# A change to a kernel

A Trainium2 kernel in raw Bass for eight cores. Each change is traced through the code before it is run; then its result is given, and at the end why.

## The inputs

The reference program's inputs, by name, type and shape, before any split over the cores:

~~~text
x: float32 [2, 512, 512]
ctx_2048: float32 [2, 1024, 512]
pos_BxS2: int32 [2, 1024]
itok_BxS_4096_4607: int32 [2, 512]
L0_xattn_Wq: float32 [2048, 512]
L0_xattn_Wk: float32 [512, 512]
L0_xattn_Wv: float32 [512, 512]
L0_xattn_Wo: float32 [512, 2048]
L0_xattn_q_norm_w: float32 [128]
L0_xattn_k_norm_w: float32 [128]
L0_ffn_gate_w: float32 [8, 512]
L0_ffn_w1: float32 [8, 352, 512]
L0_ffn_w2: float32 [8, 512, 352]
L0_ffn_w3: float32 [8, 352, 512]
L0_ffn_sw1: float32 [352, 512]
L0_ffn_sw2: float32 [512, 352]
L0_ffn_sw3: float32 [352, 512]
L0_ffn_expert_bias: float32 [8]
~~~

## The kernel

This version passes the check below. Parts that the changes do not touch are left out, as marked.

~~~python
from contextlib import ExitStack
import numpy as np
from concourse import mybir
F32, F32R, BF16, I32 = mybir.dt.float32, mybir.dt.float32r, mybir.dt.bfloat16, mybir.dt.int32
ACT, ALU, AX = mybir.ActivationFunctionType, mybir.AluOpType, mybir.AxisListType
CORES = 8
P = 128
B, S, D = 2, 512, 512
CTX = 1024
H, KVH, HD = 16, 4, 128
REP = H // KVH
DC = D // P
XB, CB = S // P, CTX // P
KT = XB + CB
KEYS = CTX + S
CHUNK = 512
KC = KEYS // CHUNK
# ... lines 18 to 21 left out
E, TOP_K, F = 8, 2, 352
NF = -(-F // P)
FP = NF * P
W_EXP = 2 * DC * FP + NF * D
EARLY, LATE = KT + HALF + 2 * HD, P + DC * E + E + E * E
OWN = 3
# ... lines 28 to 36 stand in the diff
    ("q", 3), ("k", 10), ("k", 11), ("v", 9), ("v", 10), ("v", 11),
]
UNIT = {}
for _p in PROJ:
# ... lines 41 to 46 stand in the diff
assert len(FIRST_MAXIMA) == NMAX
X_FREE = 8
STEPS = KVH * KT
MAXIMA_IN = (6, 0, 2, 0, 1, 1, 2, 0, 0, 0, 1, 2, 1, 2, 2, 0, 1, 2, 1, 0, 1, 0, 0, 2, 2, 2, 2, 0, 1, 1, 1, 0, 0, 0, 0, 0)
SHIFT_AT = (8, 19, 31)
LATER_MAXIMA = [(g, k) for g in range(1, KVH) for k in range(NMAX)]
MAXIMA = {s: LATER_MAXIMA[sum(MAXIMA_IN[:s]):sum(MAXIMA_IN[:s + 1])] for s in range(len(MAXIMA_IN))}
assert sum(MAXIMA_IN) == len(LATER_MAXIMA)
RING = 3
# ... lines 56 to 68 left out
VEC_STEPS = tuple(g * KT + kt for g in range(KVH) for kt in VEC_SHIFT[g])
# ... lines 70 to 73 left out
def two_pi_parts():
    left, parts = 2 * np.pi, []
    for _ in range(3):
        e = np.floor(np.log2(left)) - 7
        part = np.floor(left / 2.0 ** e) * 2.0 ** e
# ... lines 79 to 92 left out
def build(nc, x, ctxt, early, wk, wv, wq, wo, late, wexp, sw13, sw2, out):
    with ExitStack() as top:
        def sem(name):
            return top.enter_context(nc.semaphore(name))
        def sb(name, shape, dt=F32):
            return top.enter_context(nc.sbuf_tensor(name, shape, dt))
        def overlaid(name, shape):
            with nc.sbuf_tensor(name + "_plain", shape, F32) as plain:
# ... lines 101 to 104 left out
        KV_G = 4 * KEYS
        kv_plain, kv, kv_16 = overlaid("kv", [P, KVH, KV_G])
# ... lines 107 to 109 left out
        xres = sb("xres", [P, D])
        first = sb("first", [P, EARLY])
# ... lines 112 to 115 left out
        idt = second[:, 0:P]
        gatew = second[:, P:P + DC * E].rearrange("p (c e) -> p c e", c=DC)
        ebias = second[:, P + DC * E:P + DC * E + E]
        earlier = second[:, P + DC * E + E:LATE].rearrange("p (a b) -> p a b", a=E)
# ... lines 120 to 143 left out
        def part(at, n, dt=F32):
            if dt == BF16:
                return work_16[:, 2 * at:2 * (at + n)]
# ... lines 147 to 153 stand in the diff
        kn = part(at, 2 * 512).rearrange("p (j d) -> p j d", j=2)
        at += 1024
        sq = part(at, REP * HD)
        at += REP * HD
        A_EXPERT_END = at
        kc, ks = [part(at + 1024 * a, 1024).rearrange("p (j d) -> p j d", j=2) for a in range(2)]
        at += 2048
        cos = part(at, KT * HALF).rearrange("p (t d) -> p t d", t=KT)
        at += KT * HALF
        sin = part(at, KT * HALF).rearrange("p (t d) -> p t d", t=KT)
        at += KT * HALF
        tabs = part(at, 3 * 2 * HD).rearrange("p (j a d) -> p j a d", j=3, a=2)
        at += 6 * HD
        nw = part(at, 2 * HD).rearrange("p (k d) -> p k d", k=2)
        at += 2 * HD
        xring = part(at, 2 * D).rearrange("p (j d) -> p j d", j=2)
        at += 2 * D
        assert at <= WORK
# ... lines 172 to 177 stand in the diff
        at += RING * 512
        ph = part(at, RING * 512, F32R).rearrange("p (j k) -> p j k", j=RING)
        at += RING * 512
        pl = part(at, RING * 512, F32R).rearrange("p (j k) -> p j k", j=RING)
        at += RING * 512
        wos = part(at, 2 * REP * D).rearrange("p (j h d) -> p j h d", j=2, h=REP)
        at += 2 * REP * D
        diagm = part(at, 2 * 512, F32R).rearrange("p (j k) -> p j k", j=2)
        xt_split = diagm.rearrange("p j (c k) -> p j c k", c=DC)
        at += 1024
        acc = part(at, 2 * 512).rearrange("p (j k) -> p j k", j=2)
        hs_split = part(at, 2 * FP, F32R).rearrange("p (j k) -> p j k", j=2)
# ... lines 190 to 232 left out
        banks = top.enter_context(nc.psum_tensor("banks", [P, 8, 512], F32))
        ps_p, ps_t, ps_x = [banks[:, j] for j in (0, 1, 4, 5)], [banks[:, j] for j in (2, 3)], banks[:, 6]
# ... lines 235 to 241 left out
        first_loaded, second_loaded = sem("first_loaded"), sem("second_loaded")
        wk_loaded = [sem(f"wk_loaded{c}") for c in range(DC)]
        wv_loaded = [sem(f"wv_loaded{c}") for c in range(DC)]
        wq_loaded = [sem(f"wq_loaded{j}") for j in range(2)]
        c_loaded = [sem(f"c_loaded{j}") for j in range(2)]
        x_loaded = [sem(f"x_loaded{j}") for j in range(XB)]
        wo_loaded = [sem(f"wo_loaded{j}") for j in range(2)]
        sw_loaded = sem("sw_loaded")
        expert_loaded = [sem(f"expert_loaded{e}") for e in range(E)]
        stored = sem("stored")
        pos_f, ang_step, half_ready, sin_ready, sin_squared, cos_ready = (
            sem("pos_f"), sem("ang_step"), sem("half_ready"), sem("sin_ready"), sem("sin_squared"), sem("cos_ready"))
# ... lines 254 to 265 stand in the diff
        s_mm, p_done, ph_done, pl_done, pv_mm = sem("s_mm"), sem("p_done"), sem("ph_done"), sem("pl_done"), sem("pv_mm")
        acc_done, sums_mm, inv_done = sem("acc_done"), sem("sums_mm"), sem("inv_done")
        part_sums, acc_begun = sem("part_sums"), sem("acc_begun")
        max_spread, max_copied, lowered = sem("max_spread"), sem("max_copied"), sem("lowered")
        sw_high_done, sw_low_done = sem("sw_high_done"), sem("sw_low_done")
        xt_high_done, xt_low_done = sem("xt_high_done"), sem("xt_low_done")
        hs_turned, hs_high_done, hs_low_done = sem("hs_turned"), sem("hs_high_done"), sem("hs_low_done")
        o_copied, out_mm = sem("o_copied"), sem("out_mm")
        x_added, xt_turned, xt_copied, gated, scored = (
            sem("x_added"), sem("xt_turned"), sem("xt_copied"), sem("gated"), sem("scored"))
        scores_scaled, hs_padded = sem("scores_scaled"), sem("hs_padded")
# ... lines 277 to 299 left out
        def bank(kind, i):
            return ps_p[PROJ.index((kind, i)) % len(ps_p)]
        def table(kind, i):
            return tabs[:, 2 if kind == "q" else i % 2]
        def tables_made(kind, i):
            return OWN + 2 if kind == "q" else i + 1 + (i > OWN)
        with nc.Block() as block:
            @block.sync
            def _(sp):
                def load_c(j):
                    if j >= 2:
# ... lines 311 to 340 stand in the diff
                load_wq(2)
                load_c(6)
                load_c(7)
                load_wq(3)
                sp.wait_ge(x_turned, 2)
                sp.dma_start(xring[:, 1], x[:, 3]).then_inc(x_loaded[3], 16)
                sp.wait_ge(v_mm, KT)
                for g in range(2):
                    sp.dma_start(wos[:, g], wo[g]).then_inc(wo_loaded[g], 16)
                sp.wait_ge(unit_turned, NU)
                sp.wait_ge(squared, REP * NU)
                sp.wait_ge(x_turned, XB)
                sp.dma_start(sws[:, :, :, :], sw13).then_inc(sw_loaded, 16)
                sp.dma_start(sw2s[:, :, :], sw2).then_inc(sw_loaded, 16)
                for g in range(2, KVH):
                    sp.wait_ge(out_mm, REP * (g - 1))
                    sp.dma_start(wos[:, g % 2], wo[g]).then_inc(wo_loaded[g % 2], 16)
                for j, cols in enumerate(HALVES):
                    sp.wait_ge(y_added, j + 2)
                    sp.dma_start(out[:, cols], xres[:, cols]).then_inc(stored, 16)
                sp.wait_ge(stored, 16 * len(HALVES))
            @block.tensor
# ... lines 363 to 388 stand in the diff
                        mm.then_inc(v_mm if kind == "v" else unit_mm, 1)
                def first_keys():
                    weights = wkv[:, 0]
                    for c in range(DC):
                        for i in range(2):
                            idle(ps_p[-1], FILLS[c][i])
                            pe.wait_ge(st_high, i + 1)
                            pe.wait_ge(w_high, c + 1)
                            pe.matmul(bank("k", i), st[:, SLOT[i], 0, c], weights[:, 0, c], start=(c == 0), stop=False)
                            pe.wait_ge(st_low, i + 1)
                            pe.matmul(bank("k", i), st[:, SLOT[i], 1, c], weights[:, 0, c], start=False, stop=False)
                        idle(ps_p[-1], FILLS[c][2])
                        pe.wait_ge(w_low, c + 1)
                        for i in range(2):
                            mm = pe.matmul(bank("k", i), st[:, SLOT[i], 0, c], weights[:, 1, c],
# ... lines 404 to 406 left out
                def first_values():
                    weights = wkv[:, 1]
                    pe.wait_ge(st_low, 1)
                    for c in range(DC):
                        pe.wait_ge(w_high, DC + c + 1)
                        pe.matmul(bank("v", 0), st[:, SLOT[0], 0, c], weights[:, 0, c], start=(c == 0), stop=False)
                        pe.matmul(bank("v", 0), st[:, SLOT[0], 1, c], weights[:, 0, c], start=False, stop=False)
                        pe.wait_ge(wv_low[c % 2], c // 2 + 1)
                        mm = pe.matmul(bank("v", 0), st[:, SLOT[0], 0, c], weights[:, 1, c],
                                       start=False, stop=(c == DC - 1))
                    mm.then_inc(v_mm, 1)
                def turn(kind, i):
                    u = UNIT[kind, i]
                    if u == 0:
# ... lines 421 to 434 stand in the diff
                        pe.wait_ge(second_loaded, 16)
# ... lines 436 to 441 stand in the diff
                    mm.then_inc(x_turned, 1)
                def maxima(g, k):
                    j = NMAX * g + k
                    (first, last), heads = max_part(g, k)
                    pe.wait_ge(k_high, max(UNIT["k", last - 1], UNIT["q", g]) + 1)
                    if j == X_FREE:
                        pe.wait_ge(st_low, KT)
                    elif j:
                        pe.wait_ge(max_done, j if j < X_FREE else j - 1)
                    n = (last - first) * P
                    for h in range(*heads):
                        at = (h - heads[0]) * n
                        mm = pe.matmul(ps_m[max_bank(j)][:, at:at + n], q[:, g, 0, h * P:(h + 1) * P],
                                       kh[:, g, first * P:last * P], start=True, stop=True)
                    mm.then_inc(max_mm, 1)
                def scores(s):
# ... lines 458 to 473 left out
                    mm = pe.matmul(ps_s[s % RING], kh[:, g, keys], q[:, g, 1], start=False, stop=s in VEC_STEPS)
# ... lines 475 to 602 left out
                def up(r, weights, moving):
                    if r >= 2:
                        pe.wait_ge(h_done, r - 1)
                    for k in range(2):
                        ps = (ps_1, ps_3)[k][r % 2]
                        for f in range(NF):
                            cols = slice(f * P, (f + 1) * P)
                            for c in range(DC):
                                mm = pe.matmul(ps[:, cols], weights[:, k, c, cols], moving[:, c],
                                               start=(c == 0), stop=(c == DC - 1))
                    mm.then_inc(up_mm, 1)
                def shared_up(k, chunks):
                    pe.wait_ge(sw_low_done, SW_PIECES)
                    ps = (ps_1, ps_3)[k][0][:, 0:F]
                    for c in chunks:
# ... lines 618 to 620 left out
                        mm = pe.matmul(ps, xt_split[:, 1, c], sw_high[:, k, c, 0:F], start=False, stop=(c == DC - 1))
                    if (k, c) == (1, DC - 1):
                        mm.then_inc(up_mm, 1)
                def turn_hidden():
                    pe.wait_ge(h_done, 1)
                    pe.wait_ge(hs_padded, 1)
                    for f in range(NF):
                        cols = slice(f * P, (f + 1) * P)
                        mm = pe.transpose(ps_h[:, cols], hs[:, cols], idt[:, :])
# ... lines 630 to 638 left out
                def down(r, hidden, weights):
                    pe.wait_ge(h_done, r + 1)
                    last = r == E
                    for cols, ps in zip(HALVES, ps_last) if last else ((slice(0, D), ps_y),):
                        for f in range(NF):
                            mm = pe.matmul(ps[:, 0:cols.stop - cols.start], hidden[:, f * P:(f + 1) * P],
# ... lines 645 to 675 left out
                expert_down(E - 1)
            @block.scalar
            def _(act):
# ... lines 679 to 689 stand in the diff
                    else:
                        j = C_TILES.index(i)
                        act.wait_ge(c_loaded[j % 2], 16 * (j // 2 + 1))
                        src = craw[:, j % 2]
                    copy(st[:, SLOT[i], 0], src).then_inc(st_high, 1)
                def key_weights_high(c):
                    act.wait_ge(wk_loaded[c], 16)
                    copy(wkv[:, 0, 0, c], wraw[0][:, c]).then_inc(w_high, 1)
# ... lines 698 to 708 stand in the diff
                    act.activation(turns[:, tiles], ang[:, tiles], ACT.Sin, scale=0.5).then_inc(half_ready, 1)
                    act.activation(sin[:, tiles], ang[:, tiles], ACT.Sin).then_inc(sin_ready, 1)
                def squares(kind, i):
                    u = UNIT[kind, i]
                    act.wait_ge(unit_mm, u + 1)
# ... lines 714 to 717 left out
                    for h in range(REP):
                        cols = slice(h * HD, (h + 1) * HD)
                        act.activation(sq[:, cols], bank(kind, i)[:, cols], ACT.Square, scale=float(HD) ** -0.5,
                                       accum_out=ss[:, u % 2, h:h + 1]).then_inc(squared, 1)
                def normed(kind, i):
                    u = UNIT[kind, i]
                    act.wait_ge(rms_done, u + 1)
                    if u >= 2:
                        act.wait_ge(rot_done, u - 1)
                        act.wait_ge(direct_done, u - 1)
                    for h in range(REP):
                        cols = slice(h * HD, (h + 1) * HD)
                        act.activation(kn[:, u % 2, cols], bank(kind, i)[:, cols], ACT.Copy,
# ... lines 731 to 739 stand in the diff
                    act.wait_ge(unit_turned, u + 1)
                    if (kind, i) == ("q", 1):
                        act.wait_ge(cos_ready, len(ANGLE_PARTS))
                        act.wait_ge(sin_ready, len(ANGLE_PARTS))
                    if (kind, i) == ("q", KVH - 1):
                        act.wait_ge(st_low, C_TILES[-1] + 1)
                    copy(tile_of(kind, i)[0], per_head(ps_t[u % 2])).then_inc(k_high, 1)
                act.wait_ge(made, 2)
                act.activation(warm[:, 0:1], ones[:, 0:1], ACT.Sin)
                for step, *what in (
# ... lines 750 to 776 stand in the diff
                act.activation(warm[:, :], ones[:, 0:1], ACT.Exp)
                for s in range(STEPS):
                    g, kt = divmod(s, KT)
                    if s in VEC_STEPS:
                        act.wait_ge(lowered, VEC_STEPS.index(s) + 1)
# ... lines 782 to 807 left out
                    if (g and kt == 0) or s == STEPS - 1:
                        done = g if kt == 0 else KVH
# ... lines 810 to 842 left out
            def _(pool):
                def rsqrt(m):
# ... lines 845 to 848 left out
                def tables(i, j, k):
                    for a, src in ((0, cos), (1, sin)):
                        last = pool.tensor_tensor(
# ... lines 852 to 855 left out
                def key_tables(i):
# ... lines 857 to 864 left out
                def query_tables():
                    tables(OWN, 2, 1)
                def rms(kind, i):
# ... lines 868 to 874 left out
                def direct(kind, i):
                    u = UNIT[kind, i]
# ... lines 877 to 880 left out
                    pool.tensor_tensor(per_head(kc[:, u % 2]), per_head(kn[:, u % 2]),
                                       table(kind, i)[:, 0:1, :].broadcast_to([P, REP, HD]), ALU.mult)\
                        .then_inc(direct_done, 1)
                def value_weights_low(c):
# ... lines 885 to 894 stand in the diff
                pool.memset(ones[:, :], 1.0).then_inc(made, 1)
                pool.wait_ge(made, 2)
                pool.tensor_scalar(minus[:, :], ones[:, :], -1.0, None, ALU.mult).then_inc(made, 1)
                pool.wait_ge(first_loaded, 16)
                pool.tensor_scalar(nw[:, :, 0:HALF], normw[:, :, HALF:HD], -1.0, None, ALU.mult).then_inc(nw_rot, 1)
                pool.tensor_copy(nw[:, :, HALF:HD], normw[:, :, 0:HALF]).then_inc(nw_rot, 1)
# ... lines 901 to 917 stand in the diff
                pool.wait_ge(rot_done, NU)
                pool.wait_ge(direct_done, NU)
# ... lines 920 to 923 left out
                for s in range(STEPS):
# ... lines 925 to 930 left out
                    if (g, kt) in SW_AT:
                        n = SW_AT[g, kt]
                        plain, high, low = sw_piece(n)
# ... lines 934 to 949 left out
            def _(dve):
                def angles(k, first, last):
# ... lines 952 to 959 left out
                    for step in range(first, last):
                        if step or k:
                            dve.wait_ge(ang_step, ANGLE_STEPS * k + step)
                        if step == 0:
                            done = dve.tensor_tensor(
                                a, posf[:, tiles].rearrange("p (t a) -> p t a", a=1).broadcast_to(shape),
                                invf[:, :].rearrange("p (a d) -> p a d", a=1).broadcast_to(shape), ALU.mult)
                        elif step == 1:
                            done = dve.tensor_scalar(whole, a, 1 / (2 * np.pi), round_up, ALU.mult, ALU.add)
                        elif step == 2:
                            done = dve.tensor_scalar(whole, whole, round_up, None, ALU.subtract)
                        elif step < ANGLE_STEPS - 1:
                            done = dve.scalar_tensor_tensor(out=a, in0=whole, scalar=-two_pi_parts()[step - 3], in1=a,
                                                            op0=ALU.mult, op1=ALU.add)
                        else:
                            limit = float(np.float32(3.1415925))
                            done = dve.tensor_scalar(a, a, limit, -limit, ALU.min, ALU.max)
                        done.then_inc(ang_step, 1)
                def cosines(k):
# ... lines 979 to 983 left out
                def low(i):
                    dve.wait_ge(st_high, i + 1)
                    if i in X_TILES:
                        src = ps_x.rearrange("p (c k) -> p c k", c=DC)
                    else:
                        src = craw[:, C_TILES.index(i) % 2]
                    dve.tensor_tensor(st[:, SLOT[i], 1], src, st[:, SLOT[i], 0].bitcast(F32), ALU.subtract)\
                        .then_inc(st_low, 1)
                def key_weights_low(c):
                    dve.wait_ge(w_high, c + 1)
                    dve.tensor_tensor(wkv[:, 0, 1, c], wraw[0][:, c], wkv[:, 0, 0, c].bitcast(F32), ALU.subtract)\
                        .then_inc(w_low, 1)
                def value_weights_low(c):
# ... lines 997 to 1006 stand in the diff
                    dve.bn_stats(stats[:, m, :], src).then_inc(stat_done, 1)
                    dve.wait_ge(stat_done, m + 1)
                    dve.bn_aggr(mv[:, m, :], stats[:, m, :]).then_inc(mv_done, 1)
                def normalise_x(m):
                    src = xring[:, m % 2] if m else xres[:, :]
# ... lines 1012 to 1014 left out
                    dve.tensor_scalar(dst, src, mv[:, m, 0:1], rstd[:, m:m + 1], ALU.subtract, ALU.mult)\
                        .then_inc(xn_done, 1)
                def rotate(kind, i):
                    u = UNIT[kind, i]
# ... lines 1019 to 1022 left out
                    halves = per_head(kn[:, u % 2]).rearrange("p h (a d) -> p h a d", a=2)
                    dve.tensor_tensor(per_head(ks[:, u % 2]).rearrange("p h (a d) -> p h a d", a=2), halves[:, :, ::-1, :],
                                      table(kind, i)[:, 1:2].rearrange("p h (a d) -> p h a d", a=2)
# ... lines 1026 to 1034 stand in the diff
                def turned_low(kind, i):
                    u = UNIT[kind, i]
                    dve.wait_ge(k_high, u + 1)
                    upper, lower = tile_of(kind, i)
                    dve.tensor_tensor(lower, per_head(ps_t[u % 2]), upper.bitcast(F32), ALU.subtract).then_inc(k_low, 1)
                def maxima(g, k):
                    j = NMAX * g + k
                    (first, last), heads = max_part(g, k)
                    c = (first + 2) // PER_CHUNK if g == 0 and first == 10 else first // PER_CHUNK
                    n, count = (last - first) * P, heads[1] - heads[0]
# ... lines 1045 to 1048 left out
                def shifts(g):
# ... lines 1050 to 1054 left out
                        dve.wait_ge(s_mm, KT * (g - 1))
                    else:
                        dve.wait_ge(unit_mm, NU)
# ... lines 1058 to 1086 stand in the diff
                    dve.wait_ge(out_mm, REP * g + h + 1)
                    dve.wait_ge(inv_done, g + 1)
                    if g or h:
                        dve.wait_ge(x_added, REP * g + h)
                    dve.scalar_tensor_tensor(out=xres[:, :], in0=ps_gr, scalar=inv[:, g % 2, h:h + 1], in1=xres[:, :],
                                             op0=ALU.mult, op1=ALU.add).then_inc(x_added, 1)
# ... lines 1093 to 1241 left out
    for core in range(CORES):
# ... lines 1243 to 1262 left out
~~~

## The check

Each version is built for the chip and then run in the instruction-level simulator with its race detector on. The run must end, and the outputs must be finite and agree with the reference within bounds. A version can fail by a data race, a semaphore race, a deadlock, NaN or inf, wrong values, a read of memory that it has not written, or a refusal by the build. The simulator fills memory that was never written with NaN and refuses most reads of bytes that still belong to an earlier tile.

## Change 1, to the kernel above

~~~diff
--- before.py
+++ after.py
@@ -28,9 +28,8 @@
 X_TILES = (OWN, KT - 3, KT - 2, KT - 1)
 C_TILES = tuple(i for i in range(KT) if i not in X_TILES)
 LAST = KT - 1
-ROTATING = [i for i in range(1, KT) if i not in (OWN, LAST)]
-SLOT = {i: 1 + ROTATING.index(i) % 2 if i in ROTATING else 0 for i in range(KT)}
-BEFORE = {i: max((j for j in range(i) if SLOT[j] == SLOT[i]), default=None) for i in range(KT)}
+SLOTS = 3
+SLOT = {i: i % SLOTS for i in range(KT)}
 PROJ = [
     ("k", 0), ("k", 1), ("v", 0), ("k", 2), ("v", 1), ("k", 3), ("v", 2), ("v", 3), ("v", 4), ("q", 0), ("k", 4),
     ("v", 5), ("k", 5), ("k", 6), ("k", 7), ("v", 6), ("q", 1), ("k", 8), ("v", 7), ("q", 2), ("v", 8), ("k", 9),
@@ -41,6 +40,8 @@
     if _p[0] != "v":
         UNIT[_p] = len(UNIT)
 NU = len(UNIT)
+POOL_JOINS = [u for u in UNIT if u in {("k", 4), ("k", 6)}]
+VECTOR_JOINS = [u for u in UNIT if u not in POOL_JOINS]
 FIRST_MAXIMA = [((0, 4), (h, h + 1)) for h in range(REP)] + [((4, 8), (h, h + 1)) for h in range(REP)] + [
     (tiles, heads) for tiles in ((8, 10), (10, KT)) for heads in ((0, 2), (2, 4))]
 NMAX = KC * REP
@@ -147,7 +148,7 @@
             return (work if dt == F32R else work_plain)[:, at:at + n]
         W = DC * 512
         wkv = part(0, 4 * W, F32R).rearrange("p (k j c d) -> p k j c d", k=2, j=2, c=DC)
-        wqs = part(4 * W, 2 * W, F32R).rearrange("p (j c d) -> p j c d", j=2, c=DC)
+        wqs = part(4 * W, 2 * W).rearrange("p (j c d) -> p j c d", j=2, c=DC)
         at = 6 * W
         st = part(at, 3 * 2 * D, F32R).rearrange("p (s j c k) -> p s j c k", s=3, j=2, c=DC)
         at += 6 * D
@@ -172,6 +173,8 @@
         ang, turns = [q_plain[:, g, :, :].rearrange("p j k -> p (j k)")[:, 0:KT * HALF]
                       .rearrange("p (t d) -> p t d", t=KT) for g in (2, 1)]
         craw = q_plain[:, KVH - 1, :, :].rearrange("p j (c k) -> p j c k", c=DC)
+        x_own = kv_plain[:, :, KEYS + LAST * P:KEYS + KT * P]
+        assert KVH == DC and UNIT["q", KVH - 1] < UNIT["k", LAST]
         wraw = [kv_plain[:, :, k * KEYS + CB * P:(k + 1) * KEYS] for k in (2, 3)]
         at = 0
         p = part(at, RING * 512).rearrange("p (j k) -> p j k", j=RING)
@@ -254,12 +257,12 @@
         made, nw_rot, tabs_done = sem("made"), sem("nw_rot"), sem("tabs_done")
         w_high, w_low, st_high, st_low = sem("w_high"), sem("w_low"), sem("st_high"), sem("st_low")
         wv_low = [sem(f"wv_low{j}") for j in range(2)]
-        wq_low = [sem(f"wq_low{j}") for j in range(2)]
         stat_done, mv_done, vare_done, rstd_done = sem("stat_done"), sem("mv_done"), sem("vare_done"), sem("rstd_done")
         xn_done, x_turned = sem("xn_done"), sem("x_turned")
         unit_mm, v_mm = sem("unit_mm"), sem("v_mm")
         kn_copied, squared, rms_eps, rms_done = sem("kn_copied"), sem("squared"), sem("rms_eps"), sem("rms_done")
-        direct_done, rot_done = sem("direct_done"), sem("rot_done")
+        direct_done, rot_done, own_copied = sem("direct_done"), sem("rot_done"), sem("own_copied")
+        vector_joined, pool_joined = sem("vector_joined"), sem("pool_joined")
         unit_turned, k_high, k_low, v_high, v_low = (
             sem("unit_turned"), sem("k_high"), sem("k_low"), sem("v_high"), sem("v_low"))
         max_mm, max_done, max_joined, diagm_done = sem("max_mm"), sem("max_done"), sem("max_joined"), sem("diagm_done")
@@ -311,30 +314,24 @@
                         sp.wait_ge(st_low, C_TILES[j - 2] + 1)
                     sp.dma_start(craw[:, j % 2], ctxt[j]).then_inc(c_loaded[j % 2], 16)
                 def load_wq(g):
-                    if g < 2:
-                        for done, pieces in ((w_low, DC),) if g == 0 else ((wv_low[0], DC // 2), (wv_low[1], DC // 2)):
-                            sp.wait_ge(done, pieces)
-                    else:
-                        for done in wq_low:
-                            sp.wait_ge(done, DC // 2 * (g - 1))
-                    sp.dma_start(wraw[g % 2], wq[g]).then_inc(wq_loaded[g % 2], 16)
+                    if g >= 2:
+                        sp.wait_ge(unit_mm, UNIT["q", g - 2] + 1)
+                    sp.dma_start(wqs[:, g % 2], wq[g]).then_inc(wq_loaded[g % 2], 16)
                 load_c(0)
-                sp.dma_start(wraw[0][:, 0], wk[:, 0]).then_inc(wk_loaded[0], 16)
                 load_c(1)
-                for c in range(1, DC):
+                for c in range(DC):
                     sp.dma_start(wraw[0][:, c], wk[:, c]).then_inc(wk_loaded[c], 16)
+                sp.dma_start(first[:, :], early).then_inc(first_loaded, 16)
                 load_c(2)
                 for c in range(DC):
                     sp.dma_start(wraw[1][:, c], wv[:, c]).then_inc(wv_loaded[c], 16)
-                    if c == 0:
-                        sp.dma_start(first[:, :], early).then_inc(first_loaded, 16)
+                sp.dma_start(xres[:, :], x[:, 0]).then_inc(x_loaded[0], 16)
                 load_c(3)
-                sp.dma_start(xres[:, :], x[:, 0]).then_inc(x_loaded[0], 16)
                 sp.dma_start(second[:, :], late).then_inc(second_loaded, 16)
                 load_wq(0)
                 sp.dma_start(xring[:, 1], x[:, 1]).then_inc(x_loaded[1], 16)
+                load_c(4)
                 load_wq(1)
-                load_c(4)
                 sp.wait_ge(x_turned, 1)
                 sp.dma_start(xring[:, 0], x[:, 2]).then_inc(x_loaded[2], 16)
                 load_c(5)
@@ -363,26 +360,28 @@
             def _(pe):
                 def project(kind, i, first=0, last=DC):
                     n = PROJ.index((kind, i))
-                    tile = OWN if kind == "q" else i
-                    weights = {"k": wkv[:, 0], "v": wkv[:, 1], "q": wqs}[kind]
                     if n >= len(ps_p) and first == 0:
                         before, j = PROJ[n - len(ps_p)]
                         if before == "v":
                             pe.wait_ge(v_low, j + 1)
                         else:
                             pe.wait_ge(kn_copied, REP * (UNIT[before, j] + 1))
-                    pe.wait_ge(st_high, tile + 1)
+                    ps = bank(kind, i)
                     if kind == "q":
-                        pe.wait_ge(w_high, DC * (3 + i))
-                    ps = bank(kind, i)
-                    high, low = st[:, SLOT[tile], 0], st[:, SLOT[tile], 1]
+                        pe.wait_ge(own_copied, 1)
+                        pe.wait_ge(wq_loaded[i % 2], 16 * (i // 2 + 1))
+                        for c in range(DC):
+                            mm = pe.matmul(ps, x_own[:, c], wqs[:, i % 2, c], start=(c == 0), stop=(c == DC - 1))
+                        mm.then_inc(unit_mm, 1)
+                        return
+                    pe.wait_ge(st_high, i + 1)
+                    weights = wkv[:, 0 if kind == "k" else 1]
+                    high, low = st[:, SLOT[i], 0], st[:, SLOT[i], 1]
                     for c in range(first, last):
                         pe.matmul(ps, high[:, c], weights[:, 0, c], start=(c == 0), stop=False)
                     for c in range(first, last):
-                        if kind == "q":
-                            pe.wait_ge(wq_low[c % 2], DC // 2 * i + c // 2 + 1)
                         pe.matmul(ps, high[:, c], weights[:, 1, c], start=False, stop=False)
-                    pe.wait_ge(st_low, tile + 1)
+                    pe.wait_ge(st_low, i + 1)
                     for c in range(first, last):
                         mm = pe.matmul(ps, low[:, c], weights[:, 0, c], start=False, stop=(c == DC - 1))
                     if last == DC:
@@ -421,14 +420,13 @@
                         pe.wait_ge(second_loaded, 16)
                     if u >= 2:
                         pe.wait_ge(k_low, u - 1)
-                    pe.wait_ge(direct_done, u + 1)
-                    pe.wait_ge(rot_done, u + 1)
+                    if (kind, i) in POOL_JOINS:
+                        pe.wait_ge(pool_joined, POOL_JOINS.index((kind, i)) + 1)
+                    else:
+                        pe.wait_ge(vector_joined, VECTOR_JOINS.index((kind, i)) + 1)
                     for h in range(REP):
                         cols = slice(h * P, (h + 1) * P)
-                        pe.matmul(ps_t[u % 2][:, cols], kc[:, u % 2, cols], idt[:, :], start=True, stop=False,
-                                  is_transpose=True)
-                        mm = pe.matmul(ps_t[u % 2][:, cols], ks[:, u % 2, cols], idt[:, :], start=False, stop=True,
-                                       is_transpose=True)
+                        mm = pe.transpose(ps_t[u % 2][:, cols], kc[:, u % 2, cols], idt[:, :])
                     mm.then_inc(unit_turned, 1)
                 def turn_x(m):
                     if m == 0:
@@ -436,6 +434,8 @@
                     pe.wait_ge(xn_done, m + 1)
                     if m:
                         pe.wait_ge(st_low, X_TILES[m - 1] + 1)
+                    if m == 1:
+                        pe.wait_ge(own_copied, 1)
                     for c in range(DC):
                         cols = slice(c * P, (c + 1) * P)
                         mm = pe.transpose(ps_x[:, cols], xring[:, m % 2, cols], idt[:, :])
@@ -679,11 +679,9 @@
                 def copy(dst, src):
                     return act.activation(dst, src, ACT.Copy)
                 def high(i):
-                    if i == LAST:
-                        act.wait_ge(unit_mm, UNIT["q", KVH - 1] + 1)
-                    elif BEFORE[i] is not None:
-                        act.wait_ge(unit_mm, UNIT["k", BEFORE[i]] + 1)
-                        act.wait_ge(v_mm, BEFORE[i] + 1)
+                    if i >= SLOTS:
+                        act.wait_ge(unit_mm, UNIT["k", i - SLOTS] + 1)
+                        act.wait_ge(v_mm, i - SLOTS + 1)
                     if i in X_TILES:
                         act.wait_ge(x_turned, X_TILES.index(i) + 1)
                         src = ps_x.rearrange("p (c k) -> p c k", c=DC)
@@ -698,11 +696,9 @@
                 def value_weights_high(c):
                     act.wait_ge(wv_loaded[c], 16)
                     copy(wkv[:, 1, 0, c], wraw[1][:, c]).then_inc(w_high, 1)
-                def query_weights_high(g, c):
-                    act.wait_ge(wq_loaded[g % 2], 16 * (g // 2 + 1))
-                    if g:
-                        act.wait_ge(unit_mm, UNIT["q", g - 1] + 1)
-                    copy(wqs[:, 0, c], wraw[g % 2][:, c]).then_inc(w_high, 1)
+                def own_plain():
+                    act.wait_ge(x_turned, 1)
+                    copy(x_own, ps_x.rearrange("p (c k) -> p c k", c=DC)).then_inc(own_copied, 1)
                 def sines(k):
                     tiles = ANGLE_PARTS[k]
                     act.wait_ge(ang_step, ANGLE_STEPS * (k + 1))
@@ -731,9 +727,6 @@
                                        scale=rr[:, u % 2, h:h + 1]).then_inc(kn_copied, 1)
                 def value_high(i):
                     act.wait_ge(v_mm, i + 1)
-                    if i == CB:
-                        for done in wq_low:
-                            act.wait_ge(done, DC // 2 * (KVH - 1))
                     copy(vh[:, :, i * P:(i + 1) * P], per_head(bank("v", i))).then_inc(v_high, 1)
                 def turned_high(kind, i):
                     u = UNIT[kind, i]
@@ -750,27 +743,21 @@
                     (high, 0), (key_weights_high, 0), (key_weights_high, 1), (high, 1), (key_weights_high, 2),
                     (high, 2), (key_weights_high, 3), (value_weights_high, 0), (value_weights_high, 1),
                     (squares, "k", 0), (value_weights_high, 2), (value_weights_high, 3), (sines, 0),
-                    (squares, "k", 1), (normed, "k", 0), (query_weights_high, 0, 0), (value_high, 0),
-                    (squares, "k", 2), (query_weights_high, 0, 1), (normed, "k", 1), (high, 3),
-                    (query_weights_high, 0, 2), (high, 4), (query_weights_high, 0, 3), (value_high, 1),
-                    (normed, "k", 2), (squares, "k", 3), (high, 5), (sines, 1), (turned_high, "k", 0),
-                    (normed, "k", 3), (value_high, 2), (squares, "q", 0), (turned_high, "k", 1), (value_high, 3),
-                    (query_weights_high, 1, 0), (value_high, 4), (query_weights_high, 1, 1),
-                    (query_weights_high, 1, 2), (turned_high, "k", 2), (high, 6), (query_weights_high, 1, 3),
-                    (normed, "q", 0), (squares, "k", 4), (high, 7), (squares, "k", 5), (normed, "k", 4),
-                    (value_high, 5), (squares, "k", 6), (turned_high, "k", 3), (sines, 2), (normed, "k", 5),
-                    (high, 8), (normed, "k", 6), (turned_high, "q", 0), (squares, "k", 7),
-                    (query_weights_high, 2, 0), (query_weights_high, 2, 1), (query_weights_high, 2, 2),
-                    (value_high, 6), (normed, "k", 7), (query_weights_high, 2, 3), (turned_high, "k", 4),
-                    (squares, "q", 1), (turned_high, "k", 5), (squares, "k", 8), (high, 9), (value_high, 7),
-                    (normed, "q", 1), (query_weights_high, 3, 0), (turned_high, "k", 6), (query_weights_high, 3, 1),
-                    (query_weights_high, 3, 2), (normed, "k", 8), (squares, "q", 2), (high, 10),
-                    (turned_high, "k", 7), (query_weights_high, 3, 3), (squares, "k", 9), (turned_high, "q", 1),
-                    (normed, "q", 2), (squares, "q", 3), (value_high, 8), (normed, "k", 9), (high, 11),
-                    (normed, "q", 3), (squares, "k", 10), (turned_high, "k", 8), (squares, "k", 11),
-                    (turned_high, "q", 2), (normed, "k", 10), (turned_high, "k", 9), (turned_high, "q", 3),
-                    (normed, "k", 11), (value_high, 9), (turned_high, "k", 10), (value_high, 10),
-                    (turned_high, "k", 11), (value_high, 11),
+                    (squares, "k", 1), (normed, "k", 0), (value_high, 0), (squares, "k", 2), (normed, "k", 1),
+                    (high, 3), (own_plain,), (high, 4), (value_high, 1), (normed, "k", 2), (squares, "k", 3),
+                    (high, 5), (sines, 1), (turned_high, "k", 0), (normed, "k", 3), (value_high, 2),
+                    (squares, "q", 0), (turned_high, "k", 1), (value_high, 3), (value_high, 4),
+                    (turned_high, "k", 2), (high, 6), (normed, "q", 0), (squares, "k", 4), (high, 7),
+                    (squares, "k", 5), (normed, "k", 4), (value_high, 5), (squares, "k", 6), (turned_high, "k", 3),
+                    (sines, 2), (normed, "k", 5), (high, 8), (normed, "k", 6), (turned_high, "q", 0),
+                    (squares, "k", 7), (value_high, 6), (normed, "k", 7), (turned_high, "k", 4), (squares, "q", 1),
+                    (turned_high, "k", 5), (squares, "k", 8), (high, 9), (value_high, 7), (normed, "q", 1),
+                    (turned_high, "k", 6), (normed, "k", 8), (squares, "q", 2), (high, 10), (turned_high, "k", 7),
+                    (squares, "k", 9), (turned_high, "q", 1), (normed, "q", 2), (squares, "q", 3), (value_high, 8),
+                    (normed, "k", 9), (high, 11), (normed, "q", 3), (squares, "k", 10), (turned_high, "k", 8),
+                    (squares, "k", 11), (turned_high, "q", 2), (normed, "k", 10), (turned_high, "k", 9),
+                    (turned_high, "q", 3), (normed, "k", 11), (value_high, 9), (turned_high, "k", 10),
+                    (value_high, 10), (turned_high, "k", 11), (value_high, 11),
                 ):
                     step(*what)
                 act.wait_ge(made, 3)
@@ -885,10 +872,11 @@
                     pool.wait_ge(w_high, DC + c + 1)
                     pool.tensor_tensor(wkv[:, 1, 1, c], wraw[1][:, c], wkv[:, 1, 0, c].bitcast(F32), ALU.subtract)\
                         .then_inc(wv_low[1], 1)
-                def query_weights_low(g, c):
-                    pool.wait_ge(w_high, DC * (2 + g) + c + 1)
-                    pool.tensor_tensor(wqs[:, 1, c], wraw[g % 2][:, c], wqs[:, 0, c].bitcast(F32), ALU.subtract)\
-                        .then_inc(wq_low[1], 1)
+                def join(kind, i):
+                    u = UNIT[kind, i]
+                    pool.wait_ge(direct_done, u + 1)
+                    pool.wait_ge(rot_done, u + 1)
+                    pool.tensor_tensor(kc[:, u % 2], kc[:, u % 2], ks[:, u % 2], ALU.add).then_inc(pool_joined, 1)
                 def load_expert(e):
                     pool.dma_start(experts[e], wexp[e]).then_inc(expert_loaded[e], 16)
                 pool.memset(mhalf[:, :], -0.5).then_inc(made, 1)
@@ -901,17 +889,15 @@
                 pool.wait_ge(nw_rot, 2)
                 for step, *what in (
                     (value_weights_low, 1), (rms, "k", 0), (value_weights_low, 3), (rsqrt, 0), (key_tables, 0),
-                    (rms, "k", 1), (direct, "k", 0), (key_tables, 1), (query_weights_low, 0, 1), (direct, "k", 1),
-                    (rms, "k", 2), (rms, "k", 3), (rsqrt, 1), (query_weights_low, 0, 3), (key_tables, 2), (rsqrt, 2),
-                    (direct, "k", 2), (key_tables, 3), (query_tables,), (direct, "k", 3), (rms, "q", 0),
-                    (query_weights_low, 1, 1), (query_weights_low, 1, 3), (direct, "q", 0), (rms, "k", 4),
-                    (rms, "k", 5), (key_tables, 4), (direct, "k", 4), (rms, "k", 6), (key_tables, 5),
-                    (direct, "k", 5), (rsqrt, 3), (key_tables, 6), (rms, "k", 7), (direct, "k", 6), (key_tables, 7),
-                    (rms, "q", 1), (query_weights_low, 2, 1), (query_weights_low, 2, 3), (key_tables, 8),
-                    (direct, "k", 7), (rms, "k", 8), (direct, "q", 1), (query_weights_low, 3, 1), (key_tables, 9),
-                    (rms, "q", 2), (direct, "k", 8), (query_weights_low, 3, 3), (rms, "k", 9), (direct, "q", 2),
-                    (rms, "q", 3), (direct, "k", 9), (key_tables, 10), (key_tables, 11), (rms, "k", 10),
-                    (direct, "q", 3), (rms, "k", 11), (direct, "k", 10), (direct, "k", 11),
+                    (rms, "k", 1), (direct, "k", 0), (key_tables, 1), (direct, "k", 1), (rms, "k", 2), (rms, "k", 3),
+                    (rsqrt, 1), (key_tables, 2), (rsqrt, 2), (direct, "k", 2), (key_tables, 3), (query_tables,),
+                    (direct, "k", 3), (rms, "q", 0), (direct, "q", 0), (rms, "k", 4), (rms, "k", 5), (key_tables, 4),
+                    (direct, "k", 4), (join, "k", 4), (rms, "k", 6), (key_tables, 5), (direct, "k", 5), (rsqrt, 3),
+                    (key_tables, 6), (rms, "k", 7), (direct, "k", 6), (join, "k", 6), (key_tables, 7), (rms, "q", 1),
+                    (key_tables, 8), (direct, "k", 7), (rms, "k", 8), (direct, "q", 1), (key_tables, 9),
+                    (rms, "q", 2), (direct, "k", 8), (rms, "k", 9), (direct, "q", 2), (rms, "q", 3),
+                    (direct, "k", 9), (key_tables, 10), (key_tables, 11), (rms, "k", 10), (direct, "q", 3),
+                    (rms, "k", 11), (direct, "k", 10), (direct, "k", 11),
                 ):
                     step(*what)
                 pool.wait_ge(v_mm, KT)
@@ -997,10 +983,11 @@
                     dve.wait_ge(w_high, DC + c + 1)
                     dve.tensor_tensor(wkv[:, 1, 1, c], wraw[1][:, c], wkv[:, 1, 0, c].bitcast(F32), ALU.subtract)\
                         .then_inc(wv_low[0], 1)
-                def query_weights_low(g, c):
-                    dve.wait_ge(w_high, DC * (2 + g) + c + 1)
-                    dve.tensor_tensor(wqs[:, 1, c], wraw[g % 2][:, c], wqs[:, 0, c].bitcast(F32), ALU.subtract)\
-                        .then_inc(wq_low[0], 1)
+                def join(kind, i):
+                    u = UNIT[kind, i]
+                    dve.wait_ge(direct_done, u + 1)
+                    dve.wait_ge(rot_done, u + 1)
+                    dve.tensor_tensor(kc[:, u % 2], kc[:, u % 2], ks[:, u % 2], ALU.add).then_inc(vector_joined, 1)
                 def statistics(m):
                     src = xring[:, m % 2] if m else xres[:, :]
                     dve.wait_ge(x_loaded[m], 16)
@@ -1026,9 +1013,6 @@
                                       .broadcast_to([P, REP, 2, HALF]), ALU.mult).then_inc(rot_done, 1)
                 def value_low(i):
                     dve.wait_ge(v_high, i + 1)
-                    if i == CB:
-                        for done in wq_low:
-                            dve.wait_ge(done, DC // 2 * KVH)
                     cols = slice(i * P, (i + 1) * P)
                     dve.tensor_tensor(vl[:, :, cols], per_head(bank("v", i)), vh[:, :, cols].bitcast(F32), ALU.subtract)\
                         .then_inc(v_low, 1)
@@ -1058,29 +1042,29 @@
                     diagonal(dve, diagm[:, g % 2].rearrange("p (h k) -> p h k", h=REP), mtop[:, g % 2], REP)\
                         .then_inc(diagm_done, 1)
                 for step, *what in (
-                    (key_weights_low, 0), (low, 0), (low, 1), (key_weights_low, 1), (key_weights_low, 2),
+                    (low, 0), (low, 1), (key_weights_low, 0), (key_weights_low, 1), (key_weights_low, 2),
                     (key_weights_low, 3), (low, 2), (angles, 0, 0, 3), (value_weights_low, 0), (angles, 0, 3, 4),
                     (angles, 0, 4, 6), (value_weights_low, 2), (angles, 0, 6, 7), (statistics, 0), (angles, 0, 7, 8),
-                    (angles, 1, 0, 2), (cosines, 0), (statistics, 1), (normalise_x, 0), (rotate, "k", 0), (low, 3),
-                    (value_low, 0), (angles, 1, 2, 4), (angles, 1, 4, 6), (statistics, 2), (query_weights_low, 0, 0),
-                    (low, 4), (angles, 1, 6, 7), (value_low, 1), (angles, 1, 7, 8), (rotate, "k", 1),
-                    (angles, 2, 0, 1), (query_weights_low, 0, 2), (cosines, 1), (value_low, 2), (normalise_x, 1),
-                    (low, 5), (rotate, "k", 2), (angles, 2, 1, 2), (turned_low, "k", 0), (value_low, 3),
-                    (angles, 2, 2, 4), (value_low, 4), (angles, 2, 4, 5), (normalise_x, 2), (low, 6),
-                    (query_weights_low, 1, 0), (rotate, "k", 3), (angles, 2, 5, 6), (turned_low, "k", 1),
-                    (query_weights_low, 1, 2), (rotate, "q", 0), (turned_low, "k", 2), (low, 7), (angles, 2, 6, 7),
-                    (value_low, 5), (angles, 2, 7, 8), (turned_low, "k", 3), (cosines, 2), (rotate, "k", 4),
-                    (statistics, 3), (low, 8), (rotate, "k", 5), (turned_low, "q", 0), (normalise_x, 3),
-                    (turned_low, "k", 4), (query_weights_low, 2, 0), (query_weights_low, 2, 2), (maxima, 0, 0),
-                    (value_low, 6), (low, 9), (value_low, 7), (rotate, "k", 6), (maxima, 0, 1), (turned_low, "k", 5),
-                    (rotate, "k", 7), (rotate, "q", 1), (turned_low, "k", 6), (maxima, 0, 2), (rotate, "k", 8),
-                    (low, 10), (query_weights_low, 3, 0), (turned_low, "k", 7), (maxima, 0, 3),
-                    (query_weights_low, 3, 2), (rotate, "q", 2), (maxima, 0, 4), (turned_low, "q", 1),
-                    (value_low, 8), (low, 11), (rotate, "k", 9), (turned_low, "k", 8), (rotate, "q", 3),
-                    (maxima, 0, 5), (turned_low, "q", 2), (maxima, 0, 6), (turned_low, "k", 9), (maxima, 0, 7),
-                    (rotate, "k", 10), (rotate, "k", 11), (value_low, 9), (turned_low, "q", 3), (maxima, 0, 8),
-                    (maxima, 0, 9), (value_low, 10), (maxima, 0, 10), (turned_low, "k", 10), (maxima, 0, 11),
-                    (shifts, 0), (value_low, 11), (turned_low, "k", 11),
+                    (angles, 1, 0, 2), (cosines, 0), (statistics, 1), (normalise_x, 0), (rotate, "k", 0),
+                    (join, "k", 0), (low, 3), (value_low, 0), (angles, 1, 2, 4), (angles, 1, 4, 6), (statistics, 2),
+                    (low, 4), (angles, 1, 6, 7), (value_low, 1), (angles, 1, 7, 8), (rotate, "k", 1), (join, "k", 1),
+                    (angles, 2, 0, 1), (cosines, 1), (value_low, 2), (normalise_x, 1), (low, 5), (rotate, "k", 2),
+                    (join, "k", 2), (angles, 2, 1, 2), (turned_low, "k", 0), (value_low, 3), (angles, 2, 2, 4),
+                    (value_low, 4), (angles, 2, 4, 5), (normalise_x, 2), (low, 6), (rotate, "k", 3), (join, "k", 3),
+                    (angles, 2, 5, 6), (turned_low, "k", 1), (rotate, "q", 0), (join, "q", 0), (turned_low, "k", 2),
+                    (low, 7), (angles, 2, 6, 7), (value_low, 5), (angles, 2, 7, 8), (turned_low, "k", 3),
+                    (cosines, 2), (rotate, "k", 4), (statistics, 3), (low, 8), (rotate, "k", 5), (join, "k", 5),
+                    (turned_low, "q", 0), (normalise_x, 3), (turned_low, "k", 4), (maxima, 0, 0), (value_low, 6),
+                    (low, 9), (value_low, 7), (rotate, "k", 6), (maxima, 0, 1), (turned_low, "k", 5),
+                    (rotate, "k", 7), (join, "k", 7), (rotate, "q", 1), (join, "q", 1), (turned_low, "k", 6),
+                    (maxima, 0, 2), (rotate, "k", 8), (join, "k", 8), (low, 10), (turned_low, "k", 7),
+                    (maxima, 0, 3), (rotate, "q", 2), (join, "q", 2), (maxima, 0, 4), (turned_low, "q", 1),
+                    (value_low, 8), (low, 11), (rotate, "k", 9), (join, "k", 9), (turned_low, "k", 8),
+                    (rotate, "q", 3), (join, "q", 3), (maxima, 0, 5), (turned_low, "q", 2), (maxima, 0, 6),
+                    (turned_low, "k", 9), (maxima, 0, 7), (rotate, "k", 10), (join, "k", 10), (rotate, "k", 11),
+                    (join, "k", 11), (value_low, 9), (turned_low, "q", 3), (maxima, 0, 8), (maxima, 0, 9),
+                    (value_low, 10), (maxima, 0, 10), (turned_low, "k", 10), (maxima, 0, 11), (shifts, 0),
+                    (value_low, 11), (turned_low, "k", 11),
                 ):
                     step(*what)
                 def add_head(g, h):
~~~

### Trace

1. The hunks in order.
 - `SLOT = {i: i % SLOTS ...}`: `st` tiles rotate over three slots; `BEFORE` and `ROTATING` go.
 - `POOL_JOINS`, `VECTOR_JOINS`: lists that index two new semaphores.
 - `wqs`: same bytes (4W to 6W), now plain F32, two whole-weight slots.
 - `x_own`: alias of `kv_plain`, columns 2944 to 3072 of each group.
 - Semaphores: `wq_low` goes; `own_copied`, `vector_joined`, `pool_joined` arrive.
 - SP: `load_wq` writes `wqs` directly; the loads are reordered.
 - PE: q projects as plain fp32; `turn` transposes a joined `kc`; `turn_x(1)` gains a wait.
 - ACT: `high` waits by slot; `own_plain` replaces query splits; a wait leaves `value_high`.
 - GpSimd and DVE: `join` replaces `query_weights_low`; a wait leaves `value_low`.

2. Slots. `high(i)` waits `unit_mm >= UNIT["k", i-3]+1` and `v_mm >= i-2`. Tile 3 takes slot 0 after k0 and v0. Tile 4 takes slot 1 after k1 and v1. Tile 7 follows k4 and v4; tile 11 follows k8 and v8. Values are projected in index order, so the counts name the right tiles. The last reader of a slot is k or v, because q no longer reads `st`. `first_keys` still uses slots 0 and 1. Closed.

3. Shapes for q. `x_own[:, c]` is [128,128], `wqs[:, i % 2, c]` is [128,512], and the output is one 2 KiB bank. Both operands are F32 in SBUF. The `DC` matmuls use `start` on c=0 and `stop` on c=3. The DMA destination `wqs[:, j]` is [128,4,512], like the `wraw` slice `wq[g]` filled before.

4. Can `wqs` be overwritten while q reads it? `load_wq(2)` waits `unit_mm >= 5`, and q0 is unit 4. `load_wq(3)` waits 10, and q1 is unit 9. The readers wait 16, 16, 32 and 32 on `wq_loaded` by parity. Later overlays such as `diagm` are written after `unit_mm, NU`, and `wos` after `v_mm, KT`. Closed.

5. Does `x_own` live long enough? Its bytes are the low key half of tile 11 in all four groups. The writer is `own_plain`, with `own_copied` awaited by q. The next writer is `turned_low("k", 11)`, behind `k_high`, `unit_turned` and k11. The assertion places q3 (13) before k11 (15). `wraw` occupies 4096 to 4608 and 5632 to 6144, so it does not overlap. Closed by `UNIT["q", KVH - 1] < UNIT["k", LAST]`.

6. The removed `CB` waits. `value_high(8)` writes bytes of `wraw[0]`. Its last readers are the key splits, awaited by `first_keys` through `w_low`. `value_low(8)` writes `wraw[1]`, whose last readers post `wv_low`, awaited by `first_values` before v0's last matmul. No query weights land there now. Closed.

7. Joins. Each waits `direct_done` and `rot_done` at u+1, then adds `ks` into `kc` with identical in and out patterns. Vector order is k0,k1,k2,k3,q0,k5,k7,q1,k8,q2,k9,q3,k10,k11, which equals `VECTOR_JOINS` in unit order. GpSimd does k4 then k6. `turn` waits on the matching index. The reuse waits of `direct` and `rotate` are left out; they had to wait for PE's read of both buffers already, and the join now precedes that read.

8. Does GpSimd's `(join, "k", 4)` close a cycle? It needs `rot_done >= 6`. DVE reaches `(rotate, "k", 4)` after `turned_low k3`, which needs ACT past `squares k6`. ACT's `normed k4` needs `rms k4`, and GpSimd issues that before the join. k6 at PROJ index 13 needs the bank of q0, freed by `normed q0`, earlier on ACT. `key_tables 4` also precedes the join. No cycle.

9. `(join, "k", 6)` needs `rot_done >= 8`. DVE first does `low 9` and `value_low 7`. ACT's `high 9` follows `turned_high k5` and `squares k8`; k8 needs `normed k6`, already supplied. v7 needs `normed k7`, and `rms k7` precedes this join. `rms q1` follows the join, but `normed q1` follows `value_high 7` on ACT. No cycle in the printed lists.

10. SP order creates a new dependency: x[:, 3] is queued after `load_wq(3)`, which now waits for q1. DVE's `(statistics, 3)` waits `x_loaded[3]` ahead of `low 8` and `rotate k5`. Can q1 run without those? Its bank (index 16, previous k5) needs `normed k5`, which needs `rot_done >= 5` (q0) and `rms k5`, both earlier. k7 needs tile 7, whose `low 7` precedes; v6 needs `v_low` 6 from `value_low 5`, also earlier. `turn k4` needs `pool_joined` 1, from `rotate k4`, and `k_low` 4, from `turned_low k3`, both before `statistics 3`. A `turn k5` or `maxima(0, 1)` ahead of q1 on PE would close a cycle. PE's interleaving is left out; ACT puts `squares q1` before `turned_high k5`, and DVE puts `maxima(0,1)` after `value_low 7`, which fits q1 coming first. Not a shown fault.

11. The other SP waits: `load_wq(2)` needs q0, and the following `load_c(6)` feeds k7, later in PROJ. `load_c(4)` needs `st_low` 3 and carries no q dependency. `load_c(7)` stands before `load_wq(3)`. No cycle.

12. PSUM bank 6. After `high(3)`, ACT's `own_plain` reads `ps_x`, while DVE's `low(3)`, awaiting only `st_high >= 4`, reads the same bank. Nothing orders the two reads. The Trainium skill's PSUM page counts ScalarE and VectorE reads of one bank and quadrant as a collision. The bytes are not changed by either, so no value hazard follows; whether the simulator flags two reads is not shown. The next write, `turn_x(1)`, waits both `st_low >= 4` and `own_copied`. This stays an open risk.

13. Values. Plain fp32 q replaces a high/low split product, and an fp32 add before the transpose replaces adding two transposes in PSUM. Accuracy should not fall. `project` for q ignores `first` and `last`; a split q call would sit in lines left out.

14. Weighing: buffers, counts and join indices close. The riskiest new access is the double read of bank 6, whose following write is held by `pe.wait_ge(own_copied, 1)`. Behind it stands the `x_loaded[3]` chain through q1, which the printed order appears to satisfy. No certain failure follows, so a pass is expected, with a bank conflict the likeliest alternative and a hang next.

Verdict before the run: it passes the check (chance of passing: 68 in 100).

### Result

The version failed with a data race.

~~~text
PsumBankConflict: PSUM bank conflict (core 0): DVE READ(banks) and the earlier Activation READ(banks) both use PSUM bank 6, partitions 0-31, and nothing orders them: the earlier instruction is Activation instruction #37 and engine DVE is only synchronized with Activation instructions through #36.
Prior Instruction I-1859 : ACT Activation wait:S[x_turned]>=1 out=[dt.float32@kv_plain_set+2944:[[24576, 128], [6144, 4], [1, 128]]] in=[dt.float32@banks_set+3072:[[4096, 128], [1, 512]], 0, 1, 0] func=ActivationFunctionType.Copy  update:S[own_copied]++1
Current Instruction I-3011 : DVE TensorTensor wait:S[st_high]>=4 out=[dt.float32r@work_set+12800:[[22656, 128], [1, 512]]] in=[dt.float32@banks_set+3072:[[4096, 128], [1, 512]], dt.float32@work_set+12288:[[22656, 128], [1, 512]]] op=AluOpType.subtract  update:S[st_low]++1
~~~

## Trying a fix

Step 12 found this. In the message the ACT `Activation` at `x_turned>=1` is `own_plain`, I-1859 (Activation #37); the DVE `TensorTensor` at `st_high>=4` is `low(3)`, I-3011, synchronised only through #36. It needs `own_copied`, already posted after that read. No other printed pair repeats the slip.

~~~diff
--- before.py
+++ after.py
@@ -970,4 +970,6 @@
                 def low(i):
                     dve.wait_ge(st_high, i + 1)
+                    if i == OWN:
+                        dve.wait_ge(own_copied, 1)
                     if i in X_TILES:
                         src = ps_x.rearrange("p (c k) -> p c k", c=DC)
~~~

`low(3)` now starts after `own_plain` has completed, so the two reads of bank 6 are ordered, and `turn_x(1)` still waits for both. No cycle arises: `own_plain` directly follows `high(3)` on ACT and needs only `x_turned` 1, which `high(3)` already needed. What remains is what the first fault may hide: the `x_loaded[3]` chain through q1 and the left-out reuse waits of `kc` and `ks`. They read as sound, so a pass is likelier. Chance of passing: 80 in 100.

The patched version passed the check.

The run confirms that ordering `low(3)` behind `own_plain` clears the report and that no fault or hang stood behind it; it was not run on a chip. The patch cures the fault and keeps everything the change set out to do; it only holds `low(3)`, and the Vector work after it, until `own_plain` has completed. "They read as sound", said of the reuse waits of `kc` and `ks`, guesses at left-out lines. A wait for `st_low` at `OWN + 1` in `own_plain` could order the pair instead; it was not tried.

## Why change 1 failed

The rule is in the Trainium skill's PSUM page: two engines on one bank and quadrant must be ordered, reads against reads included. Before the change, Activation read the own tile from `ps_x` only once, in `high(3)`, and that copy itself posted the count that `low(3)` awaits.

A chip would be harmed when the reads overlap: the page measured ScalarE-read with VectorE-read raising `PSUM_COLLISION`, with colliding readers mostly getting wrong data. Overlap in this kernel was not run.

The trace in hindsight. Step 12 found the exact pair and then left it as an open risk instead of a fault. It wrote "The bytes are not changed by either, so no value hazard follows", and that inference is false: the PSUM page says colliding reads mostly return wrong data. It also wrote "whether the simulator flags two reads is not shown", although the page's rule pointed to a failure under a race detector. Two printed places decide it: `(high, 3), (own_plain,)` and the sole `st_high` wait of `low`. Nothing deciding was left out.

Step 14 repeated the error with "No certain failure follows". The line it cited, `pe.wait_ge(own_copied, 1)`, does hold the next write by PE, as it says, but it does not order the Vector read.

Step 10's possible second fault, the `x_loaded[3]` chain through q1, was left open there. The patched version keeps the SP, PE and Vector orders and adds one Vector wait, and it ran to its end, so no deadlock arose from that chain.

To carry over. When a change adds an access to a PSUM bank, check that every access by another engine to the same bank and quadrant is ordered with it, in either direction. A count posted by an earlier instruction of the same engine does not cover the new access, and two reads collide as a read and a write do.
